# A change to a kernel

A Trainium2 kernel in raw Bass. Each change is traced through the code before it is run; then its result is given, and at the end why.

## The inputs

The reference program's inputs, by name, type and shape:

~~~text
L0_attn_x: float32 [2, 512, 256]
L0_attn_w_qkv: float32 [768, 256]
L0_attn_w_out: float32 [256, 256]
L0_ffn_Wg: float32 [16, 256]
L0_ffn_W1: float32 [16, 176, 256]
L0_ffn_W3: float32 [16, 176, 256]
L0_ffn_W2: float32 [16, 256, 176]
L0_ffn_Ws1: float32 [352, 256]
L0_ffn_Ws3: float32 [352, 256]
L0_ffn_Ws2: float32 [256, 352]
L0_c: float32 [2, 256]
L0_wmod: float32 [256, 1536]
L1_attn_Wq: float32 [256, 256]
L1_attn_bq: float32 [256]
L1_attn_Wk: float32 [16, 256]
L1_attn_bk: float32 [16]
L1_attn_Wv: float32 [16, 256]
L1_attn_bv: float32 [16]
L1_attn_Wo: float32 [256, 256]
L1_attn_bo: float32 [256]
L1_ffn_w12: float32 [8, 256, 256]
L1_ffn_w3: float32 [8, 256, 128]
L1_ffn_router_w: float32 [8, 256]
L1_ffn_expert_bias: float32 [8]
L1_ffn_sw1: float32 [1024, 256]
L1_ffn_sw2: float32 [1024, 256]
L1_ffn_sw3: float32 [256, 1024]
L1_c: float32 [2, 256]
L1_wmod: float32 [256, 1536]
~~~

## The kernel

This version passes the check below. Parts that the changes do not touch are left out, as marked.

~~~python
from contextlib import ExitStack
import numpy as np
import concourse.bass as bass
from concourse import mybir
F32 = mybir.dt.float32
F32R = mybir.dt.float32r
I32 = mybir.dt.int32
ACT = mybir.ActivationFunctionType
ALU = mybir.AluOpType
X = mybir.AxisListType.X
P = 128
B, S, D = 2, 512, 256
KC = D // P
NT = S // P
H, DH = 16, 16
UNITS = B * H
WIN = 64
KEYS0 = P + WIN
# ... lines 19 to 21 left out
VW = 2 * DH
OC = H * VW // P
ROWS = 4 * DH
# ... lines 25 to 31 stand in the diff
QUADS = UNITS // SLOTS
BQ = QUADS // B
WIDTH1 = [2 * P, 2 * P, 3 * P, 4 * P]
BANK1 = [(0, 0), (0, 2 * P), (1, 0), (2, 0)]
# ... lines 36 to 41 stand in the diff
SHT = [-(-n // P) for n in SHARED]
TILES = [SHT[l] + EXPERTS[l] * INTER[l] // P for l in range(2)]
GR = 16
EG = P // GR
HALVES = [n // EG for n in EXPERTS]
TW = 2 * D + D
# ... lines 48 to 54 stand in the diff
    with ctx:
        def sb(name, shape, dt=F32):
            return ctx.enter_context(nc.sbuf_tensor(name, shape, dt))
        def sem(name):
            return ctx.enter_context(nc.semaphore(name))
        PS = ctx.enter_context(nc.psum_tensor("PS", [P, 8, 512], F32))
        q_scr = [nc.dram_tensor(f"q{l}_scr", [UNITS, ROWSM, S], F32, kind="Internal").ap() for l in range(2)]
        k0_scr = nc.dram_tensor("k0_scr", [UNITS, 2, DH, S], F32, kind="Internal").ap()
        k1_scr = nc.dram_tensor("k1_scr", [B, 2, DH, S], F32, kind="Internal").ap()
        x = sb("x", [P, B, NT, D])
        ident = sb("ident", [P, P])
# ... lines 66 to 68 left out
        mask0T = maskR[:, 3 * KEYS0:5 * KEYS0]
        mask1 = maskR[:, 5 * KEYS0:5 * KEYS0 + 2 * P]
        mask1T = maskR[:, 5 * KEYS0 + 2 * P:]
# ... lines 72 to 78 stand in the diff
        modT = sb("modT", [P, 2, 8, B])
        gate = sb("gate", [P, 2, 2, B, D])
        w_raw = sb("w_raw", [P, KC, 3 * D])
        w_flat = w_raw[:, :, :].rearrange("p k n -> p (k n)").rearrange("p (c n) -> p c n", n=D)
        wqkv = [sb(f"wqkv_{n}", [P, KC, 3 * D], F32R) for n in ("hi", "lo")]
        wout = [[sb(f"wout{l}_{n}", [P, OC, D], F32R) for n in ("hi", "lo")] for l in range(2)]
        wq1 = [sb(f"wq1_{n}", [P, KC, D], F32R) for n in ("hi", "lo")]
# ... lines 86 to 97 left out
        nt_ = sb("nt", [P, B, NT])
        nm = sb("nm", [P, B, NT])
# ... lines 100 to 107 stand in the diff
        hR = [sb(f"h_{n}", [P, KC, B, S], F32R) for n in ("hi", "lo")]
        qkR = [sb(f"qk_{n}", [P, 4, S], F32R) for n in ("hi", "lo")]
        q0F = hF[:, :, :, :].rearrange("p k b t -> p (k b) t")
        qF = w_raw[:, :, :].rearrange("p k n -> p (k n)").rearrange("p (m t) -> p m t", t=S)
        qk = [sb(f"qk_slot{s}", [P, 2 * S + WIN], F32R) for s in range(SLOTS)]
# ... lines 113 to 128 stand in the diff
        xnb = [xn[:, :, :], o_parts[:, 0:2, :].rearrange("p a t -> p (a t)").rearrange("p (t d) -> p t d", d=D)]
        ytmp = xn
# ... lines 131 to 141 left out
        csel_raw = pr[1][0:SELK, 3 * KEYS0 + 3 * P:3 * KEYS0 + 5 * P]
        gact = [pr[b][:, 0:S] for b in range(B)]
# ... lines 144 to 150 stand in the diff
        wqkv_high = sem("wqkv_high")
        wqkv_ready = sem("wqkv_ready")
# ... lines 153 to 158 left out
        mod_ps = sem("mod_ps")
        modT_taken = sem("modT_taken")
        gate_taken = sem("gate_taken")
# ... lines 162 to 173 left out
        v_taken = sem("v_taken")
        v1_taken = sem("v1_taken")
        q0F_ready = sem("q0F_ready")
        qF_ready = sem("qF_ready")
# ... lines 178 to 184 stand in the diff
        lg_ps = sem("lg_ps")
        z_ready = sem("z_ready")
# ... lines 187 to 191 left out
        cB_ready = sem("cB_ready")
        out_written = sem("out_written")
# ... lines 194 to 201 stand in the diff
                "w0", "w1", "hi_w", "split", "g", "u", "silu", "gu", "hid", "hi", "lo", "w2",
# ... lines 203 to 208 left out
        def store_maxima(eng, l, b):
            for part, done in ((0, "mhi"), (1, "mlo")):
                eng.wait_ge(at[l][done], b + 1)
                eng.dma_start(q_scr[l][b * H:(b + 1) * H, ROWS + part, :].rearrange("u (t q) -> u t q", q=P),
                              mxT[part][:, b, :].bitcast(F32)).then_inc(at[l][f"mw{b}"], 16)
        @block.sync
        def _(sp):
            def load(name, dst, src):
                sp.dma_start(dst, src).then_inc(loaded[name], 16)
# ... lines 218 to 225 left out
            load("mask", mask_raw, io["mask"])
            load("csel", csel_raw, io["csel"])
# ... lines 228 to 234 stand in the diff
            load("bq", bq[:, :], io["bq"])
            load("bk", bk[:, :], io["bk"])
# ... lines 237 to 239 left out
            for n, (name, w) in enumerate((("wout0", OC), ("wq1", KC), ("wout1", OC))):
                if n:
                    sp.wait_ge(split, n)
                else:
                    sp.wait_ge(wqkv_ready, 1)
                load(name, w_flat[:, 0:w, :], io[name].rearrange("k p n -> p k n"))
            for b in range(B):
                for i, m in enumerate(ORDER0[b]):
                    u = b * H + 8 * (m % 2)
                    for part, done in ((0, qhi), (1, qlo)):
                        sp.wait_ge(done, 4 * b + i + 1)
                        src = qkR[part][:, m, :].bitcast(F32)
                        if m >= 2:
                            sp.dma_start(k0_scr[u:u + 8, part, :, :], src).then_inc(scr0_written[m], 16)
                        else:
# ... lines 255 to 281 stand in the diff
                sp.wait_ge(scr0_written[m], 16 * (4, 2)[m // 2] * B)
            load_attention(0)
            def load_ffn(l, p, s, i):
                if not (isinstance(p, int) and p == 0):
                    sp.wait_ge(ff[l]["split"], 2 * p + s - 1)
# ... lines 287 to 315 left out
            for b in range(B):
                for i in range(2):
                    sp.wait_ge(x_new, 2 * B * 3 + 2 * b + i + 1)
                    rows = slice(b * S + i * S // 2, b * S + (i + 1) * S // 2)
# ... lines 320 to 323 left out
        def _(pool):
            order = [0]
            def then(ins):
                order[0] += 1
                ins.then_inc(pool_order, 1)
                pool.wait_ge(pool_order, order[0])
            for tile in [cparts[:, :, :, :], V1[:, :, :, :], zeroR[:, :].bitcast(F32), k1[:, :, :].bitcast(F32)] \
                    + [t[:, :].bitcast(F32) for t in qk] + [t[:, :, :] for t in Vs]:
                nc.gpsimd.memset(tile, 0.0).then_inc(consts, 1)
            pool.wait_ge(loaded["ident"], 16)
            nc.gpsimd.tensor_copy(identR[:, :], ident[:, :]).then_inc(consts, 1)
            pool.wait_ge(loaded["mask"], 16)
            for to, (start, end) in ((0, (0, 2)), (2, (1, 3)), (4, (2, 5))):
                nc.gpsimd.tensor_copy(maskR[:, to * KEYS0:(to + end - start) * KEYS0],
# ... lines 338 to 344 stand in the diff
                pool.wait_ge(consts, CONSTS - 5 + i)
                nc.gpsimd.memset(rows.bitcast(F32), 1.0).then_inc(consts, 1)
            pool.wait_ge(consts, CONSTS)
            for name, pair, raw in (("wout0", wout[0], w_flat[:, 0:OC, :]), ("wq1", wq1, w_flat[:, 0:KC, :]),
                                    ("wout1", wout[1], w_flat[:, 0:OC, :])):
                pool.wait_ge(loaded[name], 16)
                then(nc.gpsimd.tensor_copy(pair[0][:, :, :], raw))
                nc.gpsimd.tensor_tensor(pair[1][:, :, :], raw, pair[0][:, :, :].bitcast(F32), ALU.subtract)\
                    .then_inc(split, 1)
# ... lines 354 to 387 stand in the diff
                    pool.wait_ge(f[f"w{s}"], 16)
# ... lines 389 to 393 left out
            def early_unit(l, u, b):
                f = ff[l]
                pool.wait_ge(f["hi"], u + 1)
# ... lines 397 to 412 left out
        def _(pe):
            def ge(s, value):
                if not (isinstance(value, int) and value <= 0):
                    pe.wait_ge(s, value)
# ... lines 417 to 424 left out
            def shifts(l, j, bank):
                col = (0, 1, 3, 4)[j // 2] * D + (j % 2) * P
                for k in range(KC):
                    ins = nc.tensor.matmul(PS[:, bank, (l * 8 + j) * B:(l * 8 + j + 1) * B], wmod[l][:, k, col:col + P],
                                           sc[:, l, k, :], start=k == 0, stop=k == KC - 1)
                return ins
            pe.wait_ge(sc_done, 1)
            pe.wait_ge(loaded["wmod0a"], 16)
            for j in range(4):
                ins = shifts(0, j, 7)
# ... lines 435 to 442 stand in the diff
                for j in range(8):
                    ins = shifts(1, j, 7)
                ins.then_inc(mod_ps, 1)
            def gates(l):
                pe.wait_ge(scb_done, l + 1)
                if l == 0:
                    pe.wait_ge(loaded["wmod0b"], 16)
                    pe.wait_ge(v_taken, 2 * B)
                for g in range(2):
                    for b in range(B):
                        col = (2, 5)[g] * D
                        for k in range(KC):
                            ins = nc.tensor.matmul(PS[:, GATE_BANK[l] + g, b * D:(b + 1) * D],
                                                   scb[:, k * B + b, :],
                                                   wmod[l][:, k, col:col + D], start=k == 0, stop=k == KC - 1)
                ins.then_inc(mod_ps, 1)
# ... lines 459 to 474 left out
            def project0(b, m):
# ... lines 476 to 482 left out
                bank = BANK0[b][m]
# ... lines 484 to 493 left out
            def project1(b, m):
# ... lines 495 to 502 left out
                bank = BANKS1[b][m]
# ... lines 504 to 516 left out
            def scores(l, g, s, b):
# ... lines 518 to 520 left out
                if l == 0:
                    k = qkR[0][:, bass.ds(2 + (g - BQ * b) // 2, 1), :].rearrange("p m t -> p (m t)")
                    for t in range(NT):
                        bank, col = 2 * (s % 2) + t // 2, (t % 2) * KEYS0
# ... lines 525 to 535 left out
                for qt in range(NT):
                    bank, col = BANK1[qt]
# ... lines 538 to 552 left out
            def maxima_pass(l, beside):
# ... lines 554 to 558 left out
                for b in range(B):
# ... lines 560 to 570 left out
                    with pe.Fori(BQ * b + 1, BQ * (b + 1)) as g:
# ... lines 572 to 583 stand in the diff
                            nc.tensor.matmul(PS[:, bank, 0:2 * KEYS0], identR[:, :], mask0T, start=True, stop=True)
                        ins = nc.tensor.matmul(PS[:, bank, col:col + KEYS0], qk[s][:, S + WIN + kb * P:S + WIN + (kb + 1) * P],
                                               qk[s][:, kb * P:kb * P + KEYS0], start=False, stop=True,
# ... lines 587 to 631 stand in the diff
                    for c in chunks:
                        for i, (a, w) in enumerate(PASSES):
# ... lines 634 to 636 left out
                                                   skip_group_check=not first)
# ... lines 638 to 672 stand in the diff
                project0(0, m)
            maxima_pass(0, ([next0(m) for m in range(4)], [next0(4), [], next0(5), []]))
            values_pass(0)
            def out_projection(l):
                zero(*range(Y_BANK[1], Y_BANK[1] + 2))
                project_out(l, 0, range(OC), True, range(1, NT))
                pe.wait_ge(at[l]["ol"], QUADS - 1)
                project_out(l, 1, range(OC - 1), False)
                pe.wait_ge(at[l]["ol"], QUADS)
                project_out(l, 1, range(OC - 1, OC), False)
            def logits(l):
                E = EXPERTS[l]
# ... lines 685 to 710 left out
            def ffn(l):
# ... lines 712 to 776 left out
                    down(p, 0, 1)
# ... lines 778 to 784 stand in the diff
            ffn(0)
# ... lines 786 to 799 left out
        def _(act):
            def ge(s, value):
                if not (isinstance(value, int) and value <= 0):
                    act.wait_ge(s, value)
# ... lines 804 to 810 stand in the diff
                                         ACT.Copy, scale=2.0).then_inc(gate_taken, 1)
# ... lines 812 to 872 left out
            act.wait_ge(at[0]["s"], 2 * H)
            def q0_high(ms):
                for m in ms:
                    act.wait_ge(scr0_written[m], 16 * (4, 2)[m // 2])
                    act.wait_ge(q0F_ready, m + 1)
                    nc.scalar.activation(qkR[0][:, m, :], q0F[:, m, :], ACT.Copy).then_inc(qhi, 1)
# ... lines 879 to 881 left out
            take_v(1)
# ... lines 883 to 925 stand in the diff
                    act.wait_ge(cT_ps, 2 * l + b + 1)
                    nc.scalar.activation(cT[:, b, :], PS[0:SELK, 6 + b, :], ACT.Copy).then_inc(cT_ready, 1)
            def take_table(l):
                for i in range(HALVES[l] * B):
                    act.wait_ge(cB_ps, l * HALVES[0] * B + i + 1)
                    nc.scalar.activation(cB[i % B][i // B], PS[:, 6 + i % B, :], ACT.Copy).then_inc(cB_ready, 1)
# ... lines 932 to 1002 left out
            def take_q1(b, m):
                act.wait_ge(proj, 6 * B + 4 * b + m + 1)
                bank = ((0, 1, 2), (7, 6, 7))[b][m]
# ... lines 1006 to 1036 left out
        def _(dve):
            order = [0]
            def then(ins):
                order[0] += 1
                ins.then_inc(dve_order, 1)
                dve.wait_ge(dve_order, order[0])
            def ge(s, value):
                if not (isinstance(value, int) and value <= 0):
                    dve.wait_ge(s, value)
            tt, ts, stt = nc.vector.tensor_tensor, nc.vector.tensor_scalar, nc.vector.scalar_tensor_tensor
# ... lines 1047 to 1060 left out
            def norm(n):
# ... lines 1062 to 1071 left out
                stt(nm[:, :, :], mv[:, :, :, 0], -1.0, r, ALU.mult, ALU.mult).then_inc(rs_ready, 1)
                for t in range(NT):
                    ins = ts(xnb[0][:, t, :], x[:, 0, t, :], mv[:, 0, t, 0:1], rs[:, 0, t:t + 1], ALU.subtract, ALU.mult)
                ins.then_inc(xn_ready[0], 1)
                if n == 0:
# ... lines 1077 to 1084 stand in the diff
                for c in range(KC):
                    ts(hF[:, c, 0, :], PS[:, 4 + c, :], modT[:, l, j + 2 + c, 0:1], modT[:, l, j + c, 0:1],
                       ALU.mult, ALU.add).then_inc(h_ready[0], 1)
# ... lines 1088 to 1092 left out
            flatT = modT[:, :, :, :].rearrange("p l j b -> p (l j b)")
            def first_modulation():
                dve.wait_ge(mod_ps, 1)
                then(nc.vector.tensor_copy(flatT[:, 0:4 * B], PS[:, 7, 0:4 * B]))
                scales = modT[:, 0, 2:4, :]
# ... lines 1098 to 1105 stand in the diff
            def modulation1():
                dve.wait_ge(shifts1_taken, 1)
                for j in (2, 6):
                    scales = modT[:, 1, j:j + 2, :]
                    ts(scales, scales, 1.0, None, ALU.add).then_inc(modT_taken, 1)
                dve.wait_ge(modT_taken, 4)
# ... lines 1112 to 1120 stand in the diff
            norm(0)
            def maxima(l, g, s):
# ... lines 1123 to 1125 left out
                if l == 0:
                    for i in range(2):
                        ge(a["s"], 2 * u + i + 1)
                        nc.vector.tensor_reduce(nmx[:, bass.ds(NT * u + 2 * i, 2)],
                                                PS[:, 2 * h + i, 0:2 * KEYS0].rearrange("p (t k) -> p t k", k=KEYS0),
                                                X, ALU.max, negate=True).then_inc(a["mxd"], 1)
                    return
                for bank, qt, k, w in ((0, 0, 2, 2 * P), (1, 2, 1, 3 * P), (2, 3, 1, 4 * P)):
                    ge(a["s"], 3 * u + bank + 1)
                    nc.vector.tensor_reduce(nmx[:, bass.ds(NT * u + qt, k)],
                                            PS[:, 3 * h + bank, 0:k * w].rearrange("p (t k) -> p t k", k=w),
                                            X, ALU.max, negate=True).then_inc(a["mxd"], 1)
            def max_low(l, b):
                a = at[l]
# ... lines 1140 to 1159 stand in the diff
            def maxima_rest(l, b):
                with dve.Fori(BQ * b + 1, BQ * (b + 1)) as g:
# ... lines 1162 to 1175 stand in the diff
                    ALU.mult, ALU.subtract).then_inc(qlo, 1)
            maxima_first(0, 0)
            maxima_rest(0, 0)
            for i, m in enumerate(ORDER0[1]):
                dve.wait_ge(qhi, 4 + i + 1)
                tt(qkR[1][:, m, :], q0F[:, m, :], qkR[0][:, m, :].bitcast(F32), ALU.subtract).then_inc(qlo, 1)
            maxima_first(0, 1)
            spread_silu(0)
# ... lines 1184 to 1189 stand in the diff
                n = 2 * l + which
                aggregate = None
                for k in range(2 * B):
# ... lines 1193 to 1196 left out
                    tt(tmp, y, gate[:, l, which, b, :].unsqueeze(1).to_broadcast([P, 2, D]), ALU.mult).then_inc(y_gated, 1)
# ... lines 1198 to 1236 left out
            def combine_parts(c, E):
                rows = cparts[:, :, :, :].rearrange("p b t k -> p (b t) k")
                then(nc.vector.tensor_copy(cR[:, :, 0:E], c))
                hi = cR[:, :, 0:E].bitcast(F32)
                nc.vector.tensor_copy(rows[:, :, 0:E], hi)
                tt(rows[:, :, 16:16 + E], c, hi, ALU.subtract).then_inc(cp_ready, 1)
            def router0():
                E, G, T = EXPERTS[0], 4, B * NT
# ... lines 1245 to 1265 left out
            def router1():
                E, T = EXPERTS[1], B * NT
# ... lines 1268 to 1281 left out
            def ffn(l):
# ... lines 1283 to 1294 left out
                def pair(p, kind):
                    for s in range(2):
                        half = (s + SHT[l]) % HALVES[l] if routed(l, kind, s) else None
# ... lines 1298 to 1309 left out
                dve.wait_ge(f["lo"], 2 * TILES[l] - EU)
# ... lines 1311 to 1315 left out
            ffn(0)
# ... lines 1317 to 1323 stand in the diff
                    dve.wait_ge(qhi, 4 * B + 3 * b + m + 1)
                    tt(qkR[1][:, m, :], qF[:, m, :], qkR[0][:, m, :].bitcast(F32), ALU.subtract).then_inc(qlo, 1)
            def take_v1(b):
                dve.wait_ge(proj, 6 * B + 4 * b + 4)
                tt(V1[:, :, b, 0:DH], PS[:, (3, 6)[b], 0:NT * DH].rearrange("p (t d) -> p t d", d=DH),
                   bv[:, :].unsqueeze(1).to_broadcast([P, NT, DH]), ALU.add).then_inc(v1_taken, 1)
# ... lines 1330 to 1345 left out
def shape_tables():
# ... lines 1347 to 1351 left out
    causal = np.where(np.arange(P)[None, :] < q, 0.0, NEG)
    bandT = np.where((c >= q) & (c <= q + WIN), 0.0, NEG)
# ... lines 1354 to 1365 stand in the diff
def by_output_rows(w):
    w = np.pad(w.T.reshape(H, DH, D), ((0, 0), (0, VW - DH), (0, 0)))
# ... lines 1368 to 1376 left out
def kernel(**inputs):
# ... lines 1378 to 1381 left out
    arrays = {
# ... lines 1383 to 1391 left out
        "bq": np.ascontiguousarray(i["L1_attn_bq"].reshape(KC, P).T), "bk": np.tile(i["L1_attn_bk"], P // DH).reshape(P, 1),
# ... lines 1393 to 1401 left out
    io = {k: nc.dram_tensor(f"in_{k}", v.shape, F32, kind="ExternalInput").ap() for k, v in arrays.items()}
# ... lines 1403 to 1406 left out
~~~

## The check

Each version is built for the chip and then run in the instruction-level simulator with its race detector on. The run must end, and the outputs must be finite and agree with the reference within bounds. A version can fail by a data race, a semaphore race, a deadlock, NaN or inf, wrong values, a read of memory that it has not written, or a refusal by the build. The simulator fills memory that was never written with NaN and refuses most reads of bytes that still belong to an earlier tile.

## Change 1, to the kernel above

~~~diff
--- before.py
+++ after.py
@@ -25,7 +25,6 @@
 ROWSM = ROWS + 2
 MAX_BANK = [4, 6]
 Y_BANK = [0, 2]
-DEN = [[(0, S // 2, 7), (S // 2, S, 5)], [(0, S, 7)]]
 LOGIT_BANK = 5
 GATE_BANK = [6, 5]
 SLOTS = 4
@@ -36,6 +35,8 @@
 ORDER1 = [0, 1, 3, 2]
 SPAN1 = sum((NT - kb) * P for kb in range(NT))
 START1 = {kb: sum((NT - j) * P for j in ORDER1[:i]) for i, kb in enumerate(ORDER1)}
+O_BANK = [6, 7]
+SPAN0 = NT * KEYS0
 EXPERTS = [16, 8]
 INTER = [176, 128]
 SHARED = [352, 1024]
@@ -48,7 +49,7 @@
 SELK = 32
 EARLY = 2
 EU = 2 * EARLY
-CONSTS = 27
+CONSTS = 35
 RSQRT_MAGIC = float(0x5F3759DF)
 def build(nc, io, out):
     ctx = ExitStack()
@@ -72,7 +73,6 @@
         headmask = sb("headmask", [P, H])
         zeroR = sb("zeroR", [P, P], F32R)
         tri = sb("tri", [P, 16, 16])
-        esel = sb("esel", [P, P + 1])
         ct = sb("ct", [P, 2, KC, B])
         sc = sb("sc", [P, 2, KC, B])
         wmod = [sb(f"wmod{l}", [P, KC, 6 * D]) for l in range(2)]
@@ -100,8 +100,10 @@
         xn = sb("xn", [P, NT, D])
         hF = sb("hF", [P, KC, B, S])
         scb = hF[:, 0, 0, :].rearrange("p (n q) -> p n q", q=P)
-        gsign = [hF[:, 1, :, :].rearrange("p b t -> p (b t)"),
-                 wmod[0][:, :, :].rearrange("p k n -> p (k n)")[:, 0:2 * B * D]]
+        wmodF = [w[:, :, :].rearrange("p k n -> p (k n)") for w in wmod]
+        w_rawF = w_raw[:, :, :].rearrange("p k n -> p (k n)")
+        hFF = hF[:, :, :, :].rearrange("p k b t -> p (k b t)")
+        gsign = wmodF[0][:, 0:2 * B * D]
         cmpA, cmpB = (w.rearrange("p (t a b) -> p t a b", a=16, b=16)
                       for w in (wmod[0][:, :, :].rearrange("p k n -> p (k n)")[:, 0:B * NT * 16 * 16],
                                 hF[:, :, :, :].rearrange("p k b t -> p (k b t)")))
@@ -113,16 +115,18 @@
         k1 = sb("k1", [P, B, S], F32R)
         qm = [sb(f"q_masked{s}", [P, S], F32R) for s in range(SLOTS)]
         V = sb("V", [P, NT, UNITS, DH])
-        Vs = [sb(f"V_slot{s}", [P, NT, VW]) for s in range(SLOTS)]
+        Vs = [sb(f"V_slot{s}", [P, NT, VW]) for s in range(2 * SLOTS)]
         V1 = sb("V1", [P, NT, B, VW])
         nmx = sb("nmx", [P, UNITS * NT])
         mxT = [sb(f"mxT_{n}", [H * NT, B, P], F32R) for n in ("hi", "lo")]
         pr = [sb(f"pr{s}", [P, SPAN1]) for s in range(2)]
-        probs = [[pr[0], pr[1]] + [w_raw[:, i, :] for i in range(KC)],
-                 [pr[0], pr[1]] + [wmod[1][:, :, :].rearrange("p k n -> p (k n)")[:, i * SPAN1:(i + 1) * SPAN1]
-                                   for i in range(2)]]
+        probs = [[pr[0], pr[1], w_rawF[:, 0:SPAN0], w_rawF[:, SPAN0:], hFF[:, S:S + SPAN0], hFF[:, S + SPAN0:],
+                  wmodF[0][:, 2 * S:2 * S + SPAN0], wmodF[0][:, 2 * S + SPAN0:2 * S + 2 * SPAN0]],
+                 [pr[0], pr[1], wmodF[1][:, 0:SPAN1], wmodF[1][:, SPAN1:2 * SPAN1],
+                  wmodF[0][:, 0:SPAN1], wmodF[0][:, SPAN1:2 * SPAN1], w_rawF[:, 0:SPAN1], hFF[:, 0:SPAN1]]]
         o_parts = sb("o_parts", [P, 3, S])
-        oF, oR, oN = (o_parts[:, i, :] for i in range(3))
+        oF, oN = o_parts[:, 0, :], o_parts[:, 2, :]
+        rden = sb("rden", [P, NT * VW // 8])
         oT = [[w[:, :, :, :].rearrange("p k b t -> p (k b t)").rearrange("p (c t) -> p c t", t=S) for w in hR],
               [w[:, :, :] for w in qkR]]
         mask_raw = pr[1][:, 0:3 * KEYS0 + 3 * P]
@@ -144,7 +148,7 @@
         gu = [pr[b][:, S:2 * S] for b in range(B)]
         hid = [xn[:, 2 * b:2 * b + 2, :].rearrange("p t d -> p (t d)") for b in range(B)]
         hidR = [[qkR[a][:, b, :] for a in range(2)] for b in range(B)]
-        in_names = ["ct", "wmod0a", "wmod0b", "wmod1", "x0", "x1", "wqkv", "ident", "mask", "csel", "tri", "esel", "headmask", "wout0", "wq1",
+        in_names = ["ct", "wmod0a", "wmod0b", "wmod1", "x0", "x1", "wqkv", "ident", "mask", "csel", "tri", "headmask", "wout0", "wq1",
                     "wkv1", "wout1", "wg0", "wg1", "bq", "bk", "bv", "bo", "ebias"]
         loaded = {n: sem(f"ld_{n}") for n in in_names}
         consts = sem("consts")
@@ -178,7 +182,6 @@
         scr0_written = [sem(f"scr0_written{m}") for m in range(4)]
         scr1_written = sem("scr1_written")
         k1_loaded = sem("k1_loaded")
-        o_first = sem("o_first")
         y_ps = sem("y_ps")
         y_gated = sem("y_gated")
         x_new = sem("x_new")
@@ -194,8 +197,8 @@
         at = []
         for l in range(2):
             at.append({n: sem(f"at{l}_{n}") for n in (
-                "qk0", "qk1", "qk2", "qk3", "qm", "s", "mxd", "mt", "mhi", "mlo", "mw0", "mw1", "st", "p", "vs", "o", "oe", "den",
-                "rd", "od", "oh", "ol")})
+                "qk0", "qk1", "qk2", "qk3", "qm", "s", "mxd", "mt", "mhi", "mlo", "mw0", "mw1", "st", "p", "vs", "o", "oe",
+                "rd", "on", "od", "oz", "oh", "ol")})
         ff = []
         for l in range(2):
             ff.append({n: sem(f"ff{l}_{n}") for n in (
@@ -228,7 +231,6 @@
             load("wmod1", wmod[1][:, :, :], io["wmod1"].rearrange("(k p) n -> p k n", p=P))
             load("tri", tri[:, :, :], io["tri"])
             load("headmask", headmask[:, :], io["headmask"])
-            load("esel", esel[:, :], io["esel"])
             for l in range(2):
                 load(f"wg{l}", wg[l][:, :, :], io[f"wg{l}"].rearrange("k p n -> p k n"))
             load("wkv1", wkv1[:, :, :], io["wkv1"].rearrange("k p n -> p k n"))
@@ -255,27 +257,21 @@
                             for row in (2 * part, 2 * part + 1):
                                 sp.dma_start(q_scr[0][u:u + 8, row * DH:(row + 1) * DH, :], src)\
                                     .then_inc(scr0_written[m], 16)
-            def load_keys_major(l, g, s):
-                if not (isinstance(g, int) and g == 0):
-                    sp.wait_ge(at[l]["st"], (1, 2)[l] * (4 * g + s - 3))
-                u = 4 * g + s
-                sp.dma_start(qk[s][0:ROWSM, 0:S].bitcast(F32),
-                             q_scr[l][bass.ds(u, 1), :, :].rearrange("u r t -> (u r) t")).then_inc(at[l][f"qk{s}"], 16)
+            def load_keys_major(l, u):
+                s = u % SLOTS
+                if u >= SLOTS:
+                    sp.wait_ge(at[l]["st"], u - 3)
+                sp.dma_start(qk[s][0:ROWSM, 0:S].bitcast(F32), q_scr[l][u, :, :]).then_inc(at[l][f"qk{s}"], 16)
                 if l == 0:
-                    rows = k0_scr[bass.ds(u, 1), :, :, :].rearrange("u r d t -> (u r d) t")
-                    twice = bass.AP(rows.tensor, rows.offset, [[0, 2]] + list(rows.ap))
-                    sp.dma_start(qk[s][0:ROWS, S + WIN:].bitcast(F32), twice).then_inc(at[l][f"qk{s}"], 16)
+                    rows = k0_scr[u, :, :, :].rearrange("r d t -> (r d) t")
+                    for half in range(2):
+                        sp.dma_start(qk[s][half * ROWS // 2:(half + 1) * ROWS // 2, S + WIN:].bitcast(F32), rows)\
+                            .then_inc(at[l][f"qk{s}"], 16)
             def load_attention(l):
-                sp.wait_ge(at[l]["mw0"], 16 * 2)
-                for s in range(SLOTS):
-                    load_keys_major(l, 0, s)
-                with sp.Fori(1, BQ) as g:
-                    for s in range(SLOTS):
-                        load_keys_major(l, g, s)
-                sp.wait_ge(at[l]["mw1"], 16 * 2)
-                with sp.Fori(BQ, QUADS) as g:
-                    for s in range(SLOTS):
-                        load_keys_major(l, g, s)
+                for b in range(B):
+                    sp.wait_ge(at[l][f"mw{b}"], 16 * 2)
+                    for u in range(b * H, (b + 1) * H):
+                        load_keys_major(l, u)
             store_maxima(sp, 0, 0)
             sp.wait_ge(consts, CONSTS)
             for m in range(4):
@@ -338,7 +334,7 @@
                                       mask_raw[:, start * KEYS0:end * KEYS0]).then_inc(consts, 1)
             pool.wait_ge(loaded["csel"], 16)
             nc.gpsimd.tensor_copy(cselR[:, :, :].rearrange("p h q -> p (h q)"), csel_raw).then_inc(consts, 1)
-            pool.wait_ge(consts, CONSTS - 10)
+            pool.wait_ge(consts, CONSTS - 14)
             for tile in [V1[:, :, :, DH:DH + 1]] + [t[:, :, DH:DH + 1] for t in Vs]:
                 nc.gpsimd.memset(tile, 1.0).then_inc(consts, 1)
             for i, rows in enumerate([k1[ROWS:ROWSM, :, :]] + [t[ROWS:ROWSM, S + WIN:] for t in qk]):
@@ -354,34 +350,26 @@
             def ge(s, value):
                 if not (isinstance(value, int) and value <= 0):
                     pool.wait_ge(s, value)
-            def take_values(g, s):
-                u = 4 * g + s
-                ge(at[0]["o"], u - 3)
-                nc.gpsimd.tensor_tensor(Vs[s][:, :, 0:DH], V[:, :, bass.ds(u, 1), :].rearrange("p t u d -> p t (u d)"),
-                                        zeroR[:, 0:NT * DH].bitcast(F32).rearrange("p (t d) -> p t d", d=DH), ALU.add)\
-                    .then_inc(at[0]["vs"], 1)
-            def out_low(l, b, g):
-                ge(at[l]["oh"], g + 1)
-                c = bass.ds(g - BQ * b, 1)
-                nc.gpsimd.tensor_tensor(oT[b][1][:, c, :].rearrange("p c t -> p (c t)"), oN[:, :],
-                                        oT[b][0][:, c, :].rearrange("p c t -> p (c t)").bitcast(F32), ALU.subtract)\
+            def take_values(g):
+                if g >= 2:
+                    pool.wait_ge(at[0]["o"], g - 1)
+                for s in range(SLOTS):
+                    nc.gpsimd.tensor_tensor(Vs[SLOTS * (g % 2) + s][:, :, 0:DH], V[:, :, SLOTS * g + s, :],
+                                            zeroR[:, 0:NT * DH].bitcast(F32).rearrange("p (t d) -> p t d", d=DH), ALU.add)\
+                        .then_inc(at[0]["vs"], 1)
+            def out_low(l, g):
+                pool.wait_ge(at[l]["oh"], g + 1)
+                b, c = g // BQ, g % BQ
+                nc.gpsimd.tensor_tensor(oT[b][1][:, c, :], oN, oT[b][0][:, c, :].bitcast(F32), ALU.subtract)\
                     .then_inc(at[l]["ol"], 1)
             def attention(l):
-                def quad(g, b):
-                    if l == 0:
-                        for s in range(SLOTS):
-                            take_values(g, s)
-                    if b is not None:
-                        out_low(l, b, g - 2)
                 if l == 0:
                     pool.wait_ge(v_taken, 2 * B)
-                    quad(0, None)
-                    quad(1, None)
-                for b, (start, end) in enumerate(((2, BQ + 2), (BQ + 2, QUADS))):
-                    with pool.Fori(start, end) as g:
-                        quad(g, b)
-                out_low(l, B - 1, QUADS - 2)
-                out_low(l, B - 1, QUADS - 1)
+                    take_values(0)
+                for g in range(QUADS):
+                    if l == 0 and g + 1 < QUADS:
+                        take_values(g + 1)
+                    out_low(l, g)
             def weights_low(l, i, s):
                 f = ff[l]
                 if isinstance(i, int) and i < 2:
@@ -435,8 +423,9 @@
             ins.then_inc(mod_ps, 1)
             def shifts_rest0():
                 pe.wait_ge(loaded["wmod0b"], 16)
+                pe.wait_ge(v_taken, 2 * B)
                 for j in range(4, 8):
-                    ins = shifts(0, j, 7)
+                    ins = shifts(0, j, LOGIT_BANK)
                 ins.then_inc(mod_ps, 1)
             def shifts1():
                 pe.wait_ge(loaded["wmod1"], 16)
@@ -572,12 +561,13 @@
                         for s in range(SLOTS):
                             scores(l, g, s, b)
                 max_rows(l, 1)
-            def keys_major(l, g, s, b):
+            def keys_major(l, u):
                 a = at[l]
-                u = 4 * g + s
-                ge(a[f"qk{s}"], (32, 16)[l] * (g + 1))
+                s, b = u % SLOTS, u // H
+                pe.wait_ge(a[f"qk{s}"], (48, 16)[l] * (u // SLOTS + 1))
+                if u >= 2:
+                    pe.wait_ge(a["p"], u - 1)
                 if l == 0:
-                    ge(a["p"], u - 1)
                     for kb in range(NT):
                         bank, col = 2 * (s % 2) + kb // 2, (kb % 2) * KEYS0
                         if kb % 2 == 0:
@@ -587,45 +577,35 @@
                                                skip_group_check=True)
                     ins.then_inc(a["st"], 1)
                     return
-                for i, kb in enumerate(ORDER1):
-                    if i < 2:
-                        ge(a["p"], 2 * (u - 2) + i + 1)
+                for kb in ORDER1:
                     n = (NT - kb) * P
                     bank, col = 3 * (s % 2) + START1[kb] // S, START1[kb] % S
                     nc.tensor.matmul(PS[:, bank, col:col + n], k1[:, b, kb * P:(kb + 1) * P], qk[s][:, kb * P:S],
                                      start=True, stop=True)
                     ins = nc.tensor.matmul(PS[:, bank, col:col + P], identR[:, :], mask1T, start=False, stop=True,
                                            skip_group_check=True)
-                    if i in (0, NT - 1):
-                        ins.then_inc(a["st"], 1)
-            def values(l, g, h, b):
+                ins.then_inc(a["st"], 1)
+            def values(l, g):
                 a = at[l]
-                u = 4 * g + 2 * h
-                if h == 0:
-                    ge(a["oe"], g)
+                if g >= 2:
+                    pe.wait_ge(a["oe"], g - 1)
                 if l == 0:
-                    ge(a["vs"], u + 2)
-                ge(a["p"], (l + 1) * (u + 2))
+                    pe.wait_ge(a["vs"], SLOTS * (g + 1))
+                pe.wait_ge(a["p"], SLOTS * (g + 1))
                 for kb in range(NT):
-                    for s in (2 * h, 2 * h + 1):
+                    for s in range(SLOTS):
+                        slot = SLOTS * (g % 2) + s
                         if l == 0:
                             col, n = kb * KEYS0, min(KEYS0, S - kb * P)
-                            v = Vs[s][:, kb, :]
+                            v = Vs[slot][:, kb, :]
                         else:
                             col, n = START1[kb], S - kb * P
-                            v = V1[:, kb, b, :]
-                        ins = nc.tensor.matmul(PS[s * VW:(s + 1) * VW, 6, kb * P:kb * P + n], v, probs[l][s][:, col:col + n],
+                            v = V1[:, kb, g // BQ, :]
+                        ins = nc.tensor.matmul(PS[s * VW:(s + 1) * VW, O_BANK[g % 2], kb * P:kb * P + n], v,
+                                               probs[l][slot][:, col:col + n],
                                                start=kb == 0, stop=kb == NT - 1, skip_group_check=True,
                                                tile_position=(0, s * VW))
-                        if kb == NT - 1:
-                            ins.then_inc(a["o"], 1)
-            def denominators(l, g):
-                a = at[l]
-                ge(a["od"], g)
-                ge(a["oe"], g + 1)
-                for lo, hi, bank in DEN[l]:
-                    nc.tensor.matmul(PS[:, bank, 0:hi - lo], esel[:, 0:P], oF[:, lo:hi], start=True, stop=True)\
-                        .then_inc(a["den"], 1)
+                ins.then_inc(a["o"], 1)
             def project_out(l, b, chunks, first, tiles=range(NT)):
                 for t in tiles:
                     dst = PS[:, Y_BANK[b] + t // 2, (t % 2) * D:(t % 2 + 1) * D]
@@ -638,35 +618,26 @@
                     if t % 2 and chunks[-1] == OC - 1:
                         ins.then_inc(y_ps, 1)
             def values_pass(l):
-                def second(g, b):
-                    for h in range(2):
-                        for s in (2 * h, 2 * h + 1):
-                            if s < SLOTS - 2:
-                                keys_major(l, g, s + 2, b)
-                            elif isinstance(g, int) and g == BQ - 1:
-                                keys_major(l, g + 1, s + 2 - SLOTS, 1)
-                            elif not (isinstance(g, int) and g == QUADS - 1):
-                                keys_major(l, g + 1, s + 2 - SLOTS, b)
-                        if h == 0 and not (isinstance(g, int) and g == 0):
-                            denominators(l, g - 1)
-                        if l == 0 and isinstance(g, int) and g == 0 and h == 0:
-                            pe.wait_ge(gate_taken, 2)
-                        values(l, g, h, b)
                 for s in range(2):
-                    keys_major(l, 0, s, 0)
+                    keys_major(l, s)
                 if l == 0:
+                    shifts_rest0()
                     gates(0)
                 pe.wait_ge(at[l]["mlo"], B)
-                second(0, 0)
-                with pe.Fori(1, BQ - 1) as g:
-                    second(g, 0)
-                second(BQ - 1, 0)
-                with pe.Fori(BQ, QUADS - 1) as g:
-                    second(g, 1)
-                second(QUADS - 1, 1)
+                if l == 0:
+                    pe.wait_ge(gate_taken, 2)
+                for s in range(2, SLOTS):
+                    keys_major(l, s)
+                for g in range(1, QUADS):
+                    keys_major(l, SLOTS * g)
+                    keys_major(l, SLOTS * g + 1)
+                    values(l, g - 1)
+                    keys_major(l, SLOTS * g + 2)
+                    keys_major(l, SLOTS * g + 3)
+                values(l, QUADS - 1)
                 pe.wait_ge(split, (1, 3)[l])
+                pe.wait_ge(at[l]["ol"], BQ)
                 project_out(l, 0, range(OC), True, (0,))
-                denominators(l, QUADS - 1)
             def next0(*ms):
                 return [lambda m=m: project0(1, m) for m in ms]
             for m in range(6):
@@ -778,7 +749,6 @@
                 else:
                     down(p - 1, 1, 1)
             out_projection(0)
-            shifts_rest0()
             norm_transposes(1)
             zero(0, 1, 2, 3)
             logits(0)
@@ -804,7 +774,7 @@
             act.wait_ge(loaded["ct"], 16)
             nc.scalar.activation(sc[:, :, :, :], ct[:, :, :, :], ACT.Silu).then_inc(sc_done, 1)
             def gates(l):
-                act.wait_ge(mod_ps, (2, 5)[l])
+                act.wait_ge(mod_ps, (3, 5)[l])
                 bank = GATE_BANK[l]
                 for g in range(2):
                     nc.scalar.activation(gate[:, l, g, :, :].rearrange("p b d -> p (b d)"), PS[:, bank + g, :],
@@ -883,43 +853,27 @@
             max_high(0, 0)
             mask_rest(0, 1)
             max_high(0, 1)
-            def exponentials(l, g, s):
+            def exponentials(l, u):
                 a = at[l]
-                u = 4 * g + s
-                h = s % 2
-                ge(a["o"], u + 1 - SLOTS)
+                g, h, slot = u // SLOTS, u % 2, u % (2 * SLOTS)
+                if g >= 2 and u % SLOTS == 0:
+                    act.wait_ge(a["o"], g - 1)
+                act.wait_ge(a["st"], u + 1)
                 if l == 0:
-                    ge(a["st"], u + 1)
                     nc.scalar.activation(
-                        probs[l][s][:, 0:NT * KEYS0].rearrange("p (a k) -> p a k", k=2 * KEYS0),
+                        probs[l][slot][:, 0:SPAN0].rearrange("p (a k) -> p a k", k=2 * KEYS0),
                         PS[:, 2 * h:2 * h + 2, 0:2 * KEYS0], ACT.Exp)\
                         .then_inc(a["p"], 1)
                     return
                 flat = PS[:, 3 * h:3 * h + 3, :].rearrange("p a q -> p (a q)")
-                for i, (lo, hi) in enumerate(((0, S), (S, SPAN1))):
-                    ge(a["st"], 2 * u + i + 1)
-                    nc.scalar.activation(probs[l][s][:, lo:hi], flat[:, lo:hi], ACT.Exp).then_inc(a["p"], 1)
-            def out_high(l, b, g):
-                ge(at[l]["od"], g + 1)
-                nc.scalar.activation(oT[b][0][:, bass.ds(g - BQ * b, 1), :].rearrange("p c t -> p (c t)"), oN[:, :],
-                                     ACT.Copy).then_inc(at[l]["oh"], 1)
+                nc.scalar.activation(probs[l][slot][:, 0:SPAN1], flat[:, 0:SPAN1], ACT.Exp).then_inc(a["p"], 1)
             def attention(l):
-                def quad(g, b):
-                    for s in range(SLOTS):
-                        exponentials(l, g, s)
-                        if l == 0 and isinstance(g, int) and g == 0 and s == 1:
-                            gates(0)
-                        if s == 0 and b is not None:
-                            out_high(l, b, g - 2)
                 if l == 0:
                     act.wait_ge(split, 3)
-                quad(0, None)
-                quad(1, None)
-                for b, (start, end) in enumerate(((2, BQ + 2), (BQ + 2, QUADS))):
-                    with act.Fori(start, end) as g:
-                        quad(g, b)
-                out_high(l, B - 1, QUADS - 2)
-                out_high(l, B - 1, QUADS - 1)
+                for u in range(UNITS):
+                    exponentials(l, u)
+                    if l == 0 and u == 1:
+                        gates(0)
             attention(0)
             def take_rows(l):
                 for b in range(B):
@@ -1077,8 +1031,6 @@
                     dve.wait_ge(wqkv_high, 1)
                     tt(wqkv[1][:, :, :], w_raw[:, :, :], wqkv[0][:, :, :].bitcast(F32), ALU.subtract).then_inc(wqkv_ready, 1)
                     first_modulation()
-                if n == 1:
-                    modulation_rest0()
                 if n == 2:
                     modulation1()
                 dve.wait_ge(xt_ready, 2 * n + 1)
@@ -1098,8 +1050,8 @@
                 ts(scales, scales, 1.0, None, ALU.add).then_inc(modT_taken, 1)
                 dve.wait_ge(modT_taken, 1)
             def modulation_rest0():
-                dve.wait_ge(mod_ps, 3)
-                then(nc.vector.tensor_copy(flatT[:, 4 * B:8 * B], PS[:, 7, 4 * B:8 * B]))
+                dve.wait_ge(mod_ps, 2)
+                then(nc.vector.tensor_copy(flatT[:, 4 * B:8 * B], PS[:, LOGIT_BANK, 4 * B:8 * B]))
                 scales = modT[:, 0, 6:8, :]
                 ts(scales, scales, 1.0, None, ALU.add).then_inc(modT_taken, 1)
                 dve.wait_ge(modT_taken, 2)
@@ -1112,9 +1064,9 @@
             def gate_steps(l):
                 g = gate[:, l, :, :, :].rearrange("p g b d -> p (g b d)")
                 dve.wait_ge(gate_taken, 2 * (l + 1))
-                then(ts(gsign[l], g, 0.0, 0.5, ALU.is_ge, ALU.subtract))
+                then(ts(gsign, g, 0.0, 0.5, ALU.is_ge, ALU.subtract))
                 then(stt(g, g, -1.0, g, ALU.mult, ALU.max))
-                then(stt(g, g, 0.5, gsign[l], ALU.max, ALU.mult))
+                then(stt(g, g, 0.5, gsign, ALU.max, ALU.mult))
             for b in range(B):
                 dve.wait_ge(loaded[f"x{b}"], 16)
                 statistics(b, range(NT))(b + 1)
@@ -1140,20 +1092,24 @@
                 dve.wait_ge(a["mhi"], b + 1)
                 tt(mxT[1][:, b, :], PS[0:H * NT, MAX_BANK[l], 0:P], mxT[0][:, b, :].bitcast(F32), ALU.subtract)\
                     .then_inc(a["mlo"], 1)
-            def take_outputs(l, g):
+            def outputs(l, g):
                 a = at[l]
-                ge(a["od"], g)
-                ge(a["o"], 4 * g + 4)
-                nc.vector.tensor_copy(oF[:, l:], PS[:, 6, l:]).then_inc(a["oe"], 1)
-            def divide(l, g):
-                a = at[l]
-                n = len(DEN[l])
-                for i, (lo, hi, bank) in enumerate(DEN[l]):
-                    ge(a["den"], n * g + i + 1)
-                    nc.vector.reciprocal(oR[:, lo:hi], PS[:, bank, 0:hi - lo]).then_inc(a["rd"], 1)
-                ge(a["rd"], n * (g + 1))
+                blocks = oF.rearrange("p (j c) -> p j c", c=VW)
+                dve.wait_ge(a["o"], g + 1)
+                nc.vector.transpose(oF, PS[:, O_BANK[g % 2], :]).then_inc(a["oe"], 1)
+                dve.wait_ge(a["oe"], g + 1)
+                nc.vector.reciprocal(rden[:, :], blocks[:, :, DH]).then_inc(a["rd"], 1)
+                dve.wait_ge(a["rd"], g + 1)
+                tt(blocks[:, :, 0:DH], blocks[:, :, 0:DH], rden[:, :].unsqueeze(2).to_broadcast([P, NT * VW // 8, DH]),
+                   ALU.mult).then_inc(a["on"], 1)
+                dve.wait_ge(a["on"], g + 1)
                 ge(a["ol"], g)
-                tt(oN[:, :], oF[:, :], oR[:, :], ALU.mult).then_inc(a["od"], 1)
+                nc.vector.transpose(oN, oF).then_inc(a["od"], 1)
+                dve.wait_ge(a["od"], g + 1)
+                if l:
+                    nc.vector.memset(oN[:, 0:1], 0.0).then_inc(a["oz"], 1)
+                    dve.wait_ge(a["oz"], g + 1)
+                nc.vector.tensor_copy(oT[g // BQ][0][:, g % BQ, :], oN).then_inc(a["oh"], 1)
             def maxima_first(l, b):
                 for s in range(SLOTS):
                     maxima(l, BQ * b, s)
@@ -1162,14 +1118,8 @@
                     for s in range(SLOTS):
                         maxima(l, g, s)
             def outputs_pass(l):
-                if l:
-                    nc.vector.tensor_copy(oF[:, 0:1], esel[:, P:]).then_inc(o_first, 1)
-                    dve.wait_ge(o_first, 1)
-                take_outputs(l, 0)
-                divide(l, 0)
-                with dve.Fori(1, QUADS) as g:
-                    take_outputs(l, g)
-                    divide(l, g)
+                for g in range(QUADS):
+                    outputs(l, g)
             for m in range(4):
                 dve.wait_ge(qhi, m + 1)
                 stt(qkR[1][:, m, :], PS[:, m, :], SCALE if m < 2 else 1.0, qkR[0][:, m, :].bitcast(F32),
@@ -1184,6 +1134,7 @@
             max_low(0, 0)
             maxima_rest(0, 1)
             max_low(0, 1)
+            modulation_rest0()
             gate_steps(0)
             outputs_pass(0)
             def gated(l, which, banks, done, count):
@@ -1317,7 +1268,6 @@
             norm(2)
             gate_steps(1)
             dve.wait_ge(loaded["bv"], 16)
-            dve.wait_ge(loaded["esel"], 16)
             dve.wait_ge(consts, CONSTS)
             def q1_low(b):
                 for m in range(3):
@@ -1354,12 +1304,10 @@
     mask = np.concatenate([first, later, bandT, causal, np.full((P, P), NEG), causal.T], 1).astype(np.float32)
     headmask = (q // DH == np.arange(H)[None, :] % (P // DH)).astype(np.float32)
     tri = np.broadcast_to(np.tril(np.ones((16, 16)), -1), (P, 16, 16)).astype(np.float32)
-    denominator = (q % VW == DH).astype(np.float32)
-    esel = np.concatenate([denominator * (q // VW == np.arange(P)[None, :] // VW), denominator], 1).astype(np.float32)
     k = np.arange(SELK)[:, None, None]
     expert = np.arange(2)[None, :, None] * EG + np.arange(P)[None, None, :] // GR
     csel = ((k == expert) | (k == 16 + expert)).astype(np.float32).reshape(SELK, 2 * P)
-    return {"ident": np.eye(P, dtype=np.float32), "mask": mask, "tri": np.ascontiguousarray(tri), "esel": esel,
+    return {"ident": np.eye(P, dtype=np.float32), "mask": mask, "tri": np.ascontiguousarray(tri),
             "headmask": headmask, "csel": csel}
 def chunked_T(w):
     return np.ascontiguousarray(w.T.reshape(KC, P, w.shape[0]))
~~~

### Trace

1. The diff in order.
 - `DEN` goes. `O_BANK = [6, 7]` and `SPAN0 = 768` come. `CONSTS` goes from 27 to 35.
 - `esel` goes, with its load, wait and table. `gsign` moves to `wmodF[0][:, 0:1024]`.
 - `Vs` grows to 8 slots and `probs` to 8 slots per layer over `w_raw`, `hF`, `wmod`. `oR` goes and `rden` [P,16] comes.
 - Semaphores: `o_first`, `ld_esel` and two `den` go; `on` and `oz` come, twice each.
 - SP loads are unrolled, with three DMAs per layer-0 unit. Pool has `take_values(g)` and `out_low(l, g)`.
 - PE: `shifts_rest0` moves to bank 5 and before `gates(0)`. `values` handles a whole quad in bank 6 or 7. `denominators` goes.
 - ACT: exponentials are per unit, and `out_high` goes. DVE: `outputs` uses block transposes, and `modulation_rest0` moves.

2. `CONSTS`. First memsets: 4 + 4 + 8 = 16. `identR` adds 1, `maskR` 3, `cselR` 1, giving 21 = `CONSTS - 14`. Ones into `V1` and eight `Vs` give 30 = `CONSTS - 5`, which is the first `CONSTS - 5 + i`. Five row memsets end at 35. All counts match.

3. SP loads. Per layer-0 unit: 16 + 2·16 = 48 on `qk{s}`, and PE waits `(48, 16)[l] * (u // SLOTS + 1)`. The halves cover partitions 0–31 and 32–63, each from 2·16 = 32 rows. Can unit 4's increments fill unit 0's wait? Load 4 first waits `st` >= 1, which follows `keys_major(0)`, which had waited the full 48. Unit 31 waits `st` >= 28, the completion of unit 27 in the same slot. Closed.

4. Score banks. `keys_major(u)` waits `p` >= u-1, so the exponential of u-2 has left banks 0–1 or 2–3 (layer 0), 0–2 or 3–5 (layer 1). Layer 1 now makes one `st` and one `p` increment per unit, and every shown reader counts units: `st` u+1, `p` 4(g+1). START1 is 0, 512, 896 for kb 3 and 1024 for kb 2, so no group crosses a bank.

5. Could the pipeline lock? g=1: keys 4 needs `p` 3, keys 5 needs `p` 4, `values(0)` needs `p` 4 and `vs` 4. Exp 8 needs `o` >= 1, and `values(0)` is issued before keys 6. Pool does `take_values(0)`, then 1, then `out_low(0)`; `take_values(2)` needs `o` >= 1, which needs `p` 4 and `vs` 4. Middle, g=4: `values(4)` needs `oe` >= 3, `vs` 20, `p` 20, and exp 16 needs `o` >= 3. Last: `values(7)` needs `p` 32 and `oe` 6. Every wait points to earlier work.

6. Startup in layer 0. `mod_ps` is 1, then 2 by `shifts_rest0`, then 3 by `gates(0)`. ACT waits `(3, 5)[l]` and DVE waits 2. PE issues keys 0 and 1, then shifts and gates; ACT runs exp 0 and 1, then `gates(0)`; PE waits `gate_taken` 2 before values use banks 6 and 7. Bank 5 is written after `v_taken` 2·B, and the maxima of batch 1 required its q and k projections to be consumed. DVE's `modulation_rest0` comes after `max_low(0, 1)`, so `mlo` does not hang on it.

7. New probability homes in layer 0. `w_rawF` splits 1536 into 768 + 768; ACT waits `split` 3. `hFF` uses 512–1280 and 1280–2048, while `scb` is 0–512. Could `q0F` still be read there? SP waits `scr0_written` for all m times B before any load, and those stores follow `qlo`. `wmodF[0]` uses 1024–2560, and ACT passed `mod_ps` 3 before exp 2, so the last PE reads of `wmod[0]` are done. `gsign` ends at 1024, where slot 6 begins. No overlap.

8. Layer 1 homes. `wmodF[0]` 0–1280 and 1280–2560 were used by `gsign`; DVE's `gate_steps(1)` ends with completion waits before `q1_low`. Slot 7, `hFF[:, 0:1280]`, covers `scb`; the reader `gates(1)` is finished because `gate_steps(1)` waited `gate_taken` 4. Slot 6 covers `qF`, read by DVE for batch 1 too; PE waits `mlo` >= B before keys 2, and VectorE is a strict FIFO by the Trainium skill, with `max_low` later in that queue. Whether early FFN loads alias these buffers is in lines left out.

9. Value matmuls. Four column tiles s·32 share a bank but lie in different quadrants. kb 0 starts with columns 0–191; the skill says the start clears the bits of the whole bank in that quadrant, so kb 1 adds on 128–191 and overwrites 192–319. One increment on the last matmul suffices, since matmuls complete in program order. `values(2)` waits `oe` >= 1 before bank 6 is rewritten.

10. `outputs`. The skill gives the DVE transpose as independent 32×32 blocks. So `oF[32s+i, 32j+c]` holds channel c of query 32j+i, and `blocks[:, :, DH]` is the ones-column sum, 16 per partition, matching `rden`. The product normalises 16 channels and the second transpose restores the layout. Rows 17–31 are zero; row 16 keeps the raw sum, but `by_output_rows` pads weights with zeros there. The skill lists this transpose as SBUF to SBUF; VectorE may read PSUM in any dtype, and it does not say a PSUM source is refused.

11. Ordering inside it: each of `oe`, `rd`, `on`, `od`, `oz` is waited before the next dependent operation. `oN` is overwritten only after `ge(a["ol"], g)`, and Pool's read had itself waited `oh`. `oT[0]` is read after the new `pe.wait_ge(at[l]["ol"], BQ)`; batch 1 after `ol` 7 and 8. The removed `den` waits guarded accesses of the removed `denominators`.

12. Query 0 in layer 1 has no allowed key (`< q`). The old copy skipped column 0; now it is transposed and inverted before `nc.vector.memset(oN[:, 0:1], 0.0)`. Could the sum be 0, giving inf and NaN on the way? The maximum of the row is taken over equally masked scores, and its negative is in the row-maximum rows of `qk`, so the masked scores rise to about 0 and exp gives about 1. The value of `NEG` is left out, but the max uses the same rounded mask. The sum should be positive and finite, and the output column is then zeroed.

13. Space: four slots of 512 bytes and 64 bytes come, 516 go; growth is about 1.6 KB, and the total cannot be formed. Semaphores: four removed, four added.

14. No shown line yields a fault. The riskiest new access is ACT writing layer 1's slots 6 and 7 over `qF` and `scb`, closed by `pe.wait_ge(at[l]["mlo"], B)` and `dve.wait_ge(gate_taken, 2 * (l + 1))`. Residual doubts are hidden aliases and query 0. The forecast is a pass.

Verdict before the run: it passes the check (chance of passing: 77 in 100).

### Result

The version passed the check. It also gave the right result on a Trainium2 chip.

## Why change 1 passed

A near version deadlocked:

~~~text
DeadlockException: Deadlock detected!
simulate(): machine quiescent with 29 timeline(s) still parked — deadlock:
  core 0 I-3400: parked on SemWait { wait: SyncWait { sync_type: semaphore, id: 146, ant_name: Some("proj"), wait_mode: sem_ge_imm, wait_value: Some(7), wait_reg: None }, receive_overhead_ns: 8 }
  core 0 I-441: parked on SemWait { wait: SyncWait { sync_type: semaphore, id: 123, ant_name: Some("consts"), wait_mode: sem_ge_imm, wait_value: Some(25), wait_reg: None }, receive_overhead_ns: 35 }
[cut]
~~~

From that version to this one (the hunks that bear on the fault; 7 others are left out):

~~~diff
--- before.py
+++ after.py
@@ -335,5 +335,5 @@
             pool.wait_ge(loaded["csel"], 16)
             nc.gpsimd.tensor_copy(cselR[:, :, :].rearrange("p h q -> p (h q)"), csel_raw).then_inc(consts, 1)
-            pool.wait_ge(consts, CONSTS - 10)
+            pool.wait_ge(consts, CONSTS - 14)
             for tile in [V1[:, :, :, DH:DH + 1]] + [t[:, :, DH:DH + 1] for t in Vs]:
                 nc.gpsimd.memset(tile, 1.0).then_inc(consts, 1)
~~~

Pool counts itself on `consts`, so the easiest place to break was the wait before the ones are written. The increments before it are 4 fixed memsets, 4 for `qk`, 8 for `Vs`, then 1 for `identR`, 3 for `maskR` and 1 for `cselR`: 21. With `CONSTS = 35`, `pool.wait_ge(consts, CONSTS - 14)` asks for exactly 21. The 9 ones memsets then reach 30 and the 5 row memsets reach 35.

The near version kept `CONSTS - 10`, which asks for 25. The printed increments of `consts` stand on Pool, and those that would lift it past 21 come after that wait, so Pool blocks itself. The message prints this: I-441 parked on `consts` with `wait_value: Some(25)`. I-3400, parked on `proj` at 7, is likely only downstream of it; the message does not name its engine. In the kernel before the change, four `Vs` slots gave 17 increments and `CONSTS` was 27, so the same `CONSTS - 10` asked for 17.

The rule comes from the code: a wait needs its increments issued ahead of it or on another engine.

The trace in hindsight. The forecast was right. Step 2 decided it: it counted 16, then 21, which it matched to `CONSTS - 14`, then 30 and 35, all confirmed on recount. One detail of step 8 is false: `gsign` is `wmodF[0][:, 0:2 * B * D]`, columns 0–1023, as step 7 says, so it never used all of 0–1280 and none of 1280–2560; this does not change the forecast. Step 6 relied on left-out batch 1 projection lines for bank 5, step 8 left possible FFN aliases open, and step 12 argued without the printed value of `NEG`. The pass settles the outcome of these doubts for the simulator, and the chip run gave the right result. Step 10's doubt about a transpose read from PSUM is settled too: the build accepted it and the result was right.

To carry over. When a change adds buffers whose memsets count on one semaphore, recount each intermediate wait as well as the total: an offset such as `CONSTS - 10` must move with the number of increments that come after it.
